# A change to a kernel

A Trainium2 kernel in raw Bass. Each change is traced through the code before it is run; then its result is given, and at the end why.

## The inputs

From the reference program:

~~~python
kernel_name = 'mk_prb_d1_jaxref_r8_4c4b40'
~~~

The reference program's inputs, by name, type and shape:

~~~text
L0_attn_hidden: float32 [1, 2048, 128]
L0_attn_norm1_w: float32 [128]
L0_attn_norm2_w: float32 [128]
L0_attn_g_wq: float32 [128, 128]
L0_attn_g_kv_down: float32 [128, 32]
L0_attn_g_k_up: float32 [32, 32]
L0_attn_g_v_up: float32 [32, 32]
L0_attn_g_wo: float32 [128, 128]
L0_attn_l_wq: float32 [128, 128]
L0_attn_l_wk: float32 [128, 32]
L0_attn_l_wv: float32 [128, 32]
L0_attn_l_wo: float32 [128, 128]
L0_ffn_w_gate: float32 [352, 128]
L0_ffn_w_up: float32 [352, 128]
L0_ffn_w_down: float32 [128, 352]
~~~

## The kernel

This version passes the check below. Parts that the changes do not touch are left out, as marked.

~~~python
from contextlib import ExitStack
import numpy as np
import concourse.bass as bass
from concourse import mybir
ALU = mybir.AluOpType
ACT = mybir.ActivationFunctionType
AX_X = mybir.AxisListType.X
F32 = mybir.dt.float32
F16 = mybir.dt.float16
I32 = mybir.dt.int32
P = 128
S = 2048
D = 128
NH, NKV, HD = 16, 4, 8
GH = NH // NKV
LAT = 32
WIN = 32
FF = 352
CH = 512
NC = S // CH
CT = CH // P
NT = S // P
QC = NH * HD
KC = NKV * HD
SLOT = 4 * HD
QW = P - WIN
NW = CH // QW + 1
LQ = CH - (NW - 1) * QW
QB = 16
RPT = 88
QK_SCALE = 64.0
EXP_SCALE = float(1.0 / (QK_SCALE * QK_SCALE * np.sqrt(np.float32(HD))))
# ... lines 33 to 158 stand in the diff
    for item in SCHEDULE:
        job_of[item] = jobs
        jobs += n_jobs(item)
# ... lines 162 to 167 stand in the diff
    x_v = x.rearrange("a (c t p) d -> c p (a t) d", c=NC, p=P)
    out_v = out.rearrange("a (c t p) d -> c p (a t) d", c=NC, p=P)
    with ExitStack() as ctx:
        def sb(name, shape, dt=F32):
            return ctx.enter_context(nc.sbuf_tensor(name, shape, dt))
        def psum(name, shape, dt=F32):
            return ctx.enter_context(nc.psum_tensor(name, shape, dt))
        def sem(name):
            return ctx.enter_context(nc.semaphore(name))
        scores = psum("scores", [P, GH, CH])
        o_acc = psum("o_acc", [P, 2, CH])
        scratch = psum("scratch", [P, 2, CH])
        x_sb = sb("x_sb", [P, NT, D])
        xn = sb("xn", [P, NT, D])
        x1 = sb("x1", [P, CT, D])
        y = sb("y", [P, CT, D])
        rope_sb = sb("rope_sb", [P, 2, NT, 2 * HD])
        ident = sb("ident", [P, P])
        ident16 = sb("ident16", [P, P], F16)
        wq_raw = {"global": sb("g_wq_raw", [P, QC]), "local": sb("l_wq_raw", [P, QC])}
# ... lines 188 to 191 left out
        nw = {"global": sb("n1w", [P, 1]), "local": sb("n2w", [P, 1])}
        w_qkv = {"global": sb("g_wqkv", [P, QC + 2 * KC]), "local": sb("l_wqkv", [P, QC + 2 * KC])}
        wo_sb = {"global": sb("g_wo_sb", [P, D]), "local": sb("l_wo_sb", [P, D])}
# ... lines 195 to 209 stand in the diff
        nu = sb("nu", [P, CT * (NH + NKV)])
        halves = {"global": 2, "local": 1}
        q_T = [sb(f"q_T{g}", [P, CH], F16) for g in range(NKV)]
        q_pad = {k: sb(f"q_pad_{k}", [P, halves[k], NH, CH], F16) for k in ("global", "local")}
        KT = {k: [sb(f"KT_{k}{g}", [P, S if k == "global" else WIN + CH], F16) for g in range(NKV)]
              for k in ("global", "local")}
        V = {"global": sb("Vg", [P, NT, NKV, 32]), "local": sb("Vl", [P, NW, NKV, 32])}
        probs = sb("probs", [P, NP_SLOTS, GH, CH])
        o_sb = sb("o_sb", [P, 2, CH])
        rden = sb("rden", [P, CT * GH])
        att = {"global": sb("att_g", [P, CT, D]), "local": sb("att_l", [P, CT, D])}
        attT = sb("attT", [P, CH])
        wgu_raw = sb("wgu_raw", [RPT, 2 * FF // RPT, D])
        wd_raw = sb("wd_raw", [P, FF])
        wguT = sb("wguT", [P, 2 * FF])
# ... lines 225 to 237 stand in the diff
        ffn_w_loaded = sem("ffn_w_loaded")
        y_stored = sem("y_stored")
        consts_ready = sem("consts_ready")
        pool_done = sem("pool_done")
        dve_done = sem("dve_done")
        scratch_ready = sem("scratch_ready")
        scratch_emptied = sem("scratch_emptied")
        scores_ready = sem("scores_ready")
        exp_done = sem("exp_done")
        masked = sem("masked")
# ... lines 248 to 260 stand in the diff
        def _(sp):
            sp.dma_start(x_sb[:, 0:CT, :], x_v[0]).then_inc(x_loaded[0], 16)
            sp.dma_start(kvd_raw[:], g_kv_down).then_inc(attn_w_loaded, 16)
            sp.dma_start(kvup[:, 0:KC], g_k_up).then_inc(attn_w_loaded, 16)
            sp.dma_start(kvup[:, KC:2 * KC], g_v_up).then_inc(attn_w_loaded, 16)
# ... lines 266 to 295 left out
            def order(ins):
                n[0] += 1
                ins.then_inc(pool_done, 1)
                pool.wait_ge(pool_done, n[0])
# ... lines 300 to 338 left out
        def _(act):
            act.dma_start(rope_sb[:], rope_tables).then_inc(rope_loaded, 16)
            act.dma_start(wq_raw["local"][:], l_wq).then_inc(attn_w_loaded, 16)
            act.dma_start(wkv_raw[:, 0:KC], l_wk).then_inc(attn_w_loaded, 16)
# ... lines 343 to 348 stand in the diff
                    s = STEPS[n]
                    off = max(0, P * (s["kb"] - CT * s["c"])) if s["kind"] == "global" else 0
                    for pair in range(2):
                        act.wait_ge(scores_ready, 2 * n + pair + 1)
                        if n >= NP_SLOTS and pair == 0:
                            act.wait_ge(pv_done, n - NP_SLOTS + 1)
# ... lines 355 to 370 stand in the diff
            pe.wait_ge(consts_ready, 1)
            for item in SCHEDULE:
# ... lines 373 to 408 left out
                elif kind == "stack":
# ... lines 410 to 415 left out
                    for t in range(CT):
                        mm = nc.tensor.transpose(b[:, CH + P * t:CH + P * (t + 1)],
                                                 k_rep[:, t * NKV + g, :, :], ident16[:])
                    mm.then_inc(scratch_ready, 1)
                elif kind == "qk":
# ... lines 421 to 427 stand in the diff
                        if n >= 1:
                            pe.wait_ge(exp_done, 2 * n - 1 + pair)
                        if k == "global":
                            off = max(0, P * (kb - CT * c))
                            for i in (2 * pair, 2 * pair + 1):
                                mm = nc.tensor.matmul(scores[:, i, off:CH], KT[k][g][:, P * kb:P * (kb + 1)],
# ... lines 434 to 474 left out
                elif kind == "wo_turn":
                    _, k, c = item
                    b = claim(j)
                    emptied(("o_turn", group_at[(k, c, NKV - 1)]))
                    for t in range(CT):
                        mm = nc.tensor.transpose(b[:, P * t:P * (t + 1)], att[k][:, t, :], ident[:])
                    mm.then_inc(scratch_ready, 1)
                elif kind == "wo":
                    _, k, c = item
                    b = claim(j)
                    emptied(("wo_turn", k, c))
                    for t in range(CT):
# ... lines 487 to 493 stand in the diff
                        pe.wait_ge(wq_ready, m + 1)
                        for a in range(nblk):
                            mm = nc.tensor.transpose(b[:, RPT * a:RPT * (a + 1)], wgu_raw[:, nblk * m + a, :],
                                                     ident[0:RPT, 0:RPT])
                        mm.then_inc(scratch_ready, 1)
                    b = claim(j + 2)
                    pe.wait_ge(wq_ready, 3)
                    for a in range(3):
# ... lines 502 to 508 stand in the diff
                        mm = nc.tensor.transpose(b[:, P * t:P * (t + 1)], xq[:, t, :], ident[:])
# ... lines 510 to 534 stand in the diff
            count = [0]
            def order(ins):
                count[0] += 1
# ... lines 538 to 545 stand in the diff
                    order(v.tensor_tensor(t, b, b, ALU.mult))
                    order(v.scalar_tensor_tensor(u, t, -0.5, a, ALU.mult, ALU.mult))
                    order(v.scalar_tensor_tensor(b, u, 1.5, b, ALU.add, ALU.mult))
# ... lines 549 to 555 stand in the diff
                    return ap.rearrange("p (b k) -> p b k", k=1).to_broadcast([parts, nb, QB])
                order(v.tensor_reduce(amax, blocks(src), AX_X, ALU.max, apply_absolute_value=True))
                order(v.tensor_scalar(sc, amax, 1.0 / 6.0, 1e-12, ALU.mult, ALU.max))
                order(v.reciprocal(ri, sc))
                order(v.tensor_scalar(ri, ri, 1.0 - 2.0 ** -24, None, ALU.mult))
                order(v.tensor_tensor(blocks(a), blocks(src), wide(ri), ALU.mult))
                order(v.tensor_scalar(c.bitcast(I32), a.bitcast(I32), 0x7F800000, None, ALU.bitwise_and))
                order(v.tensor_scalar(c, c, 1.0, 1.5 * 2.0 ** 22, ALU.max, ALU.mult))
                order(v.tensor_tensor(a, a, c, ALU.add))
                order(v.tensor_tensor(a, a, c, ALU.subtract))
                return v.tensor_tensor(blocks(dst), blocks(a), wide(sc), ALU.mult)
            def job(j):
                dve.wait_ge(scratch_ready, j + 1)
                return scratch[:, j % 2, :]
# ... lines 570 to 573 left out
            def along(ap, n):
                return ap.rearrange("p (t a) -> p t a", a=1).to_broadcast([P, ap.shape[1], n])
            for item in SCHEDULE:
# ... lines 577 to 579 left out
                if kind == "weights":
# ... lines 581 to 585 left out
                    v.tensor_scalar(paired(g_w[:, 0:QC]), heads(wq_raw["global"][:]), n1, None, ALU.mult)
                    v.tensor_scalar(paired(l_w[:, 0:QC]), heads(wq_raw["local"][:]), n2, None, ALU.mult)
# ... lines 588 to 591 left out
                    v.tensor_scalar(g_w[:, QC + KC:QC + 2 * KC], b[:, KC:2 * KC], n1, None,
                                    ALU.mult).then_inc(scratch_emptied, 1)
# ... lines 594 to 620 stand in the diff
                    b = job(j)
                    if k == "local" and c:
                        order(v.tensor_copy(xT[k][:, 0:WIN], xT[k][:, CH:CH + WIN]))
                    v.tensor_copy(xTc, b).then_inc(scratch_emptied, 1)
                elif kind == "proj":
                    _, k, c = item
                    width = QC + 2 * KC if k == "global" else QC + KC
                    for half in range(2):
                        b = job(j + half)[:, 0:2 * width].rearrange("p (t n) -> p t n", n=width)
                        last = v.tensor_copy(raw[:, 2 * half:2 * half + 2, :], b[:, :, 0:QC + KC])
# ... lines 631 to 643 left out
                    dve.wait_ge(scratch_emptied, j + n_jobs(item))
                elif kind == "rope":
                    _, k, c = item
                    if k == "global" and c == 0:
# ... lines 648 to 685 stand in the diff
                    v.tensor_copy(k_rep[:], k_stack[:].rearrange("p (n a) s -> p n a s", a=1).to_broadcast(
                        [P, CT * NKV, GH, SLOT])).then_inc(tok_ready, 1)
# ... lines 688 to 716 stand in the diff
                    _, k, c = item
                    b = job(j).rearrange("p (t d) -> p t d", d=D)
                    if k == "global":
                        v.tensor_tensor(x1[:], xn[:, CT * c:CT * (c + 1), :], b, ALU.add).then_inc(scratch_emptied, 1)
                        dve.wait_ge(scratch_emptied, j + 1)
                    else:
                        v.tensor_tensor(y[:], x1[:], b, ALU.add).then_inc(scratch_emptied, 1)
                        dve.wait_ge(scratch_emptied, j + 1)
                elif kind == "final":
# ... lines 726 to 732 stand in the diff
                        flat = wgu_raw[:, nblk * m:nblk * (m + 1), :].rearrange("p a d -> p (a d)")
# ... lines 734 to 739 stand in the diff
                    tail = FF - 2 * P
                    v.tensor_copy(wdT[:, 0:2, :], b[:, 0:2, :])
                    v.tensor_copy(wdT[0:tail, 2, :], b[0:tail, 2, :]).then_inc(scratch_emptied, 1)
                elif kind == "quant_x":
                    c = item[1]
# ... lines 745 to 773 stand in the diff
def rope_constants():
    tables = np.zeros((P, 2, NT, 2 * HD), np.float32)
# ... lines 776 to 794 left out
~~~

## The check

Each version is built for the chip and then run in the instruction-level simulator with its race detector on. The run must end, and the outputs must be finite and agree with the reference within bounds. A version can fail by a data race, a semaphore race, a deadlock, NaN or inf, wrong values, a read of memory that it has not written, or a refusal by the build. The simulator fills memory that was never written with NaN and refuses most reads of bytes that still belong to an earlier tile.

## Change 1, to the kernel above

~~~diff
--- before.py
+++ after.py
@@ -33,126 +33,164 @@
 LN_EPS, RMS_EPS = 1e-5, 1e-6
 NP_SLOTS = 4
 PV_LAG = 2
-FFN_TILES = [[], [0, 1, 2], [3, 4, 5, 6, 7], [8, 9, 10, 11, 12, 13], [14, 15]]
+STEP = 4
+COST = {"weights": (1, 4), "norm": (0, 8), "turn_x": (1, 2), "proj": (4, 4), "rope": (0, 18), "stack": (1, 2),
+        "o_turn": (1, 2), "wo_turn": (1, 2), "wo": (2, 3), "quant_w": (0, 18), "turn_w": (2, 3),
+        "quant_x": (0, 11), "turn_xq": (1, 2), "gate_up": (5, 4), "quant_h": (0, 13), "turn_h": (2, 4),
+        "down": (4, 2), "final": (0, 2)}
+DVE_AHEAD = 30
+FFN_PAIRS = [0, 1, 2, 4, 1]
+JOBS = {"weights": 2, "turn_x": 1, "proj": 2, "stack": 1, "o_turn": 1, "wo_turn": 1, "wo": 1,
+        "turn_w": 3, "turn_xq": 1, "gate_up": 2, "turn_h": 2, "down": 1}
+def n_jobs(item):
+    return JOBS.get(item[0], 0) + (item[:2] == ("proj", "local"))
 def window(w):
     if w < NW - 1:
         return QW * w, QW * w, QW
     return WIN + CH - P, CH - LQ, LQ
-def plan():
-    schedule, steps, groups = [], [], []
-    state = {"pending": [], "delayed": []}
-    def emit(*item):
-        schedule.append(item)
-    def finish_step(n):
-        emit("pv", n)
-        if steps[n]["last"]:
-            g = steps[n]["group"]
-            while state["delayed"] and state["delayed"][0][1][1] <= g - 2:
-                emit(*state["delayed"].pop(0)[1])
-            emit("o_copy", g)
-            state["delayed"].append([2, ("o_turn", g)])
-    def tick():
-        for d in state["delayed"]:
-            d[0] -= 1
-        while state["delayed"] and state["delayed"][0][0] <= 0:
-            emit(*state["delayed"].pop(0)[1])
-    def step(kind, c, g, kb, last):
+def prep(kind, c):
+    return [("norm", kind, c), ("turn_x", kind, c), ("proj", kind, c), ("rope", kind, c)] + [
+        ("stack", kind, c, g) for g in range(NKV)]
+def ffn(u):
+    first = [("quant_x", 2 * u // CT), ("turn_xq", 2 * u // CT)] if 2 * u % CT == 0 else []
+    return first + [("gate_up", 2 * u), ("gate_up", 2 * u + 1), ("quant_h", u), ("turn_h", u), ("down", u)]
+class Plan:
+    def __init__(self):
+        self.schedule, self.steps, self.groups = [], [], []
+        self.pending, self.copies, self.turns = [], [], []
+        self.pe = self.dve = 0
+        self.emptied = [0, 0]
+        self.ready = {}
+        self.done = set()
+        self.make()
+    def emit(self, item, chain=None):
+        self.schedule.append(item)
+        self.done.add(item)
+        pe, dve = COST.get(item[0], (0, 0))
+        if item[0] in COST:
+            self.pe += pe
+            self.dve = max(self.dve, self.pe) + dve
+            self.emptied += [self.dve] * n_jobs(item)
+            self.ready[chain] = self.dve + 1
+    def fits(self, item, chain):
+        return (self.ready.get(chain, 0) <= self.pe and self.dve - self.pe < DVE_AHEAD
+                and (not n_jobs(item) or self.emptied[-2] <= self.pe + 1))
+    def finish_step(self, n):
+        self.emit(("pv", n))
+        if self.steps[n]["last"]:
+            self.copies.append((len(self.steps), self.steps[n]["group"]))
+    def copy(self, now=False):
+        while self.copies and (now or self.copies[0][0] < len(self.steps)):
+            g = self.copies.pop(0)[1]
+            while self.turns and self.turns[0] <= g - 2:
+                self.emit(("o_turn", self.turns.pop(0)), "turns")
+            self.emit(("o_copy", g))
+            self.turns.append(g)
+            self.ready["turns"] = max(self.ready.get("turns", 0), self.pe + STEP)
+    def step(self, kind, c, g, kb, last):
         if kb == 0:
-            groups.append((kind, c, g))
-        n = len(steps)
-        steps.append(dict(kind=kind, c=c, g=g, kb=kb, last=last, group=len(groups) - 1,
-                          masked=kind == "local" or kb >= CT * c))
-        emit("qk", n)
-        state["pending"].append(n)
-        if len(state["pending"]) > PV_LAG:
-            finish_step(state["pending"].pop(0))
-        tick()
-    def flush():
-        while state["pending"]:
-            finish_step(state["pending"].pop(0))
-        while state["delayed"]:
-            emit(*state["delayed"].pop(0)[1])
-    def prep(kind, c):
-        return [("norm", kind, c), ("turn_x", kind, c), ("proj", kind, c), ("rope", kind, c)] + [
-            ("stack", kind, c, g) for g in range(NKV)]
-    def ffn_run(tiles):
-        out = []
-        for i in range(len(tiles) + 2):
-            if i < len(tiles):
-                t = tiles[i]
-                out += ([("quant_x", t // CT)] if t % CT == 0 else []) + [("gate_up", t)]
-            if i >= 2:
-                out.append(("down", tiles[i - 2]))
-                if tiles[i - 2] % CT == CT - 1:
-                    out.append(("ffn_end", tiles[i - 2] // CT))
-            if 1 <= i <= len(tiles):
-                out.append(("turn_h", tiles[i - 1]))
-        return out
-    def merge(a, b):
-        out, j = [], 0
-        for i, x in enumerate(a):
-            out.append(x)
-            while j < len(b) and j * len(a) < (i + 1) * len(b):
-                out.append(b[j])
-                j += 1
-        return out + b[j:]
-    def wo(kind, c):
-        return [("wo_turn", kind, c), ("wo", kind, c)]
-    def ordered(c):
-        if c == 0:
-            p = prep("global", 1)
-            return [p[:3], p[3:4], p[4:], [("ffn_weights",)]]
-        tiles = FFN_TILES[c]
-        n = len(tiles) // 3
-        f = [ffn_run(tiles[:n]), ffn_run(tiles[n:2 * n]), ffn_run(tiles[2 * n:])]
-        p, q = prep("local", c - 1), prep("global", c + 1) if c + 1 < NC else []
-        return [merge(wo("global", c - 1) + p[:3], f[0]), p[3:], merge(q, f[1]),
-                f[2][:len(f[2]) // 2] + wo("local", c - 1) + f[2][len(f[2]) // 2:]]
-    for x in [("weights",)] + prep("global", 0):
-        emit(*x)
-    for c in range(NC):
-        fill = ordered(c)
+            self.groups.append((kind, c, g))
+        n = len(self.steps)
+        self.steps.append(dict(kind=kind, c=c, g=g, kb=kb, last=last, group=len(self.groups) - 1,
+                               masked=kind == "local" or kb >= CT * c))
+        self.copy()
+        self.emit(("qk", n))
+        self.pending.append(n)
+        if len(self.pending) > PV_LAG:
+            self.finish_step(self.pending.pop(0))
+        self.pe += STEP
+    def flush(self):
+        while self.pending:
+            self.finish_step(self.pending.pop(0))
+            self.copy(now=True)
+        while self.turns:
+            self.emit(("o_turn", self.turns.pop(0)), "turns")
+    def can(self, item):
+        if item[0] == "wo_turn":
+            g = (item[1], item[2], NKV - 1)
+            return g in self.groups and ("o_turn", self.groups.index(g)) in self.done
+        if item[0] == "locals":
+            return ("stack", "local", item[1], NKV - 1) in self.done
+        if item[:2] == ("norm", "local") and item[2]:
+            return ("local", item[2] - 1, NKV - 1) in self.groups
+        if item[:2] == ("wo", "global") and item[2]:
+            return ("wo", "local", item[2] - 1) in self.done
+        if item[:2] == ("wo", "local") and item[2]:
+            return ("final", item[2] - 1) in self.done
+        return True
+    def fill(self, chains, force=False):
+        while self.turns and (force or self.fits(("o_turn",), "turns")):
+            self.emit(("o_turn", self.turns.pop(0)), "turns")
+        again = True
+        while again:
+            again = False
+            for name, items in chains.items():
+                if items and items[0][0] != "locals" and self.can(items[0]) and (force or self.fits(items[0], name)):
+                    item = items.pop(0)
+                    self.emit(item, name)
+                    again = True
+                    self.maybe_final(item)
+                    break
+    def maybe_final(self, item):
+        for c in range(NC):
+            if ("final", c) not in self.done and {("wo", "local", c), ("down", (CT * c + CT) // 2 - 1)} <= self.done:
+                self.emit(("final", c), "final")
+    def make(self):
+        for x in [("weights",)] + prep("global", 0):
+            self.emit(x, "main")
+        pairs = iter(range(NT // 2))
+        chains = {"locals": [], "main": [], "ffn": [("quant_w",), ("turn_w",)]}
+        for c in range(NC):
+            if c:
+                chains["main"] += [("wo_turn", "global", c - 1), ("wo", "global", c - 1)] + prep("local", c - 1)
+                chains["locals"] += [("locals", c - 1, g) for g in range(NKV)] + [
+                    ("wo_turn", "local", c - 1), ("wo", "local", c - 1)]
+            if c + 1 < NC:
+                chains["main"] += prep("global", c + 1)
+            for _ in range(FFN_PAIRS[c]):
+                chains["ffn"] += ffn(next(pairs))
+            for g in range(NKV):
+                n = CT * (c + 1)
+                for kb in range(n):
+                    self.step("global", c, g, kb, kb == n - 1)
+                    self.fill(chains)
+                loc = chains["locals"]
+                for _ in range(2):
+                    if loc and loc[0][0] == "locals" and self.can(loc[0]):
+                        _, lc, lg = loc.pop(0)
+                        self.step("local", lc, lg, 0, True)
+                        self.fill(chains)
+            if c + 1 < NC:
+                left = {"main": chains["main"]}
+                self.fill(left, force=True)
+        c = NC - 1
+        self.flush()
+        while chains["locals"] and chains["locals"][0][0] == "locals":
+            _, lc, lg = chains["locals"].pop(0)
+            self.step("local", lc, lg, 0, True)
+            self.fill(chains)
+        self.flush()
+        for x in [("wo_turn", "global", c), ("wo", "global", c)]:
+            self.emit(x, "main")
+        for _ in range(FFN_PAIRS[NC]):
+            chains["ffn"] += ffn(next(pairs))
+        assert next(pairs, None) is None
+        for x in prep("local", c):
+            self.emit(x, "main")
+            self.pe = max(self.pe, self.ready["main"])
+            self.fill({"locals": chains["locals"], "ffn": chains["ffn"]})
         for g in range(NKV):
-            n, f, j = CT * (c + 1), fill[g], 0
-            for kb in range(n):
-                step("global", c, g, kb, kb == n - 1)
-                lead = min(PV_LAG + 2, n - 1)
-                while kb >= lead and j < len(f) and (j < (kb - lead + 1) * len(f) / max(1, n - lead) or kb == n - 1):
-                    emit(*f[j])
-                    j += 1
-            if c and g in (1, 2):
-                for lg in (2 * g - 2, 2 * g - 1):
-                    step("local", c - 1, lg, 0, True)
-    flush()
-    c = NC - 1
-    f = ffn_run(FFN_TILES[NC])
-    for x in wo("global", c) + merge(prep("local", c), f[:len(f) // 2]):
-        emit(*x)
-    rest = f[len(f) // 2:]
-    for g in range(NKV):
-        step("local", c, g, 0, True)
-        for x in rest[len(rest) * g // NKV:len(rest) * (g + 1) // NKV]:
-            emit(*x)
-    flush()
-    for x in wo("local", c):
-        emit(*x)
-    ended = {}
-    result = []
-    for x in schedule:
-        result += [x] if x[0] != "ffn_end" else []
-        if x[0] == "ffn_end" or (x[0] == "wo" and x[1] == "local"):
-            ch = x[1] if x[0] == "ffn_end" else x[2]
-            ended[ch] = ended.get(ch, 0) + 1
-            if ended[ch] == 2:
-                result.append(("final", ch))
-    return result, steps, groups
-JOBS = {"weights": 2, "turn_x": 1, "proj": 2, "stack": 1, "o_turn": 1, "wo_turn": 1, "wo": 1,
-        "ffn_weights": 3, "quant_x": 1, "gate_up": 2, "turn_h": 1, "down": 1}
+            self.step("local", c, g, 0, True)
+            self.fill({"ffn": chains["ffn"]})
+        self.fill({"locals": chains["locals"], "ffn": chains["ffn"]}, force=True)
+        self.flush()
+        for x in [("wo_turn", "local", c), ("wo", "local", c)]:
+            self.emit(x, "main")
+            self.maybe_final(x)
 def build(nc, x, norm1_w, norm2_w, g_wq, g_kv_down, g_k_up, g_v_up, g_wo, l_wq, l_wk, l_wv, l_wo,
           w_gate, w_up, w_down, rope_tables, out):
-    SCHEDULE, STEPS, GROUPS = plan()
-    def n_jobs(item):
-        return JOBS.get(item[0], 0) + (item[:2] == ("proj", "local"))
+    plan = Plan()
+    SCHEDULE, STEPS, GROUPS = plan.schedule, plan.steps, plan.groups
     job_of, jobs = {}, 0
     nth = {}
     seen = {}
@@ -162,6 +200,7 @@
         nth[item] = seen.get(item[0], 0)
         seen[item[0]] = nth[item] + 1
     masked_before = [sum(s["masked"] for s in STEPS[:n + 1]) for n in range(len(STEPS))]
+    stack_job = {job_of[i]: nth[i] + 1 for i in SCHEDULE if i[0] == "stack"}
     PREPS = [item[1:3] for item in SCHEDULE if item[0] == "norm"]
     last_step = {s["group"]: n for n, s in enumerate(STEPS) if s["last"]}
     group_at = {g: G for G, g in enumerate(GROUPS)}
@@ -195,15 +234,16 @@
         xr = sb("xr", [P, CT, D])
         xT = {"global": sb("xTg", [P, CH]), "local": sb("xTl", [P, WIN + CH])}
         raw = sb("raw", [P, CT, QC + KC])
-        rot_a = sb("rot_a", [P, CT, QC + KC])
-        rot_b = sb("rot_b", [P, CT, QC + KC])
-        q_tok = sb("q_tok", [P, CT * NH, HD])
-        k_tok = sb("k_tok", [P, CT * NKV, HD])
+        tmp = [sb(f"tmp{i}", [P, 2 * FF]) for i in range(2)]
+        rot_a, rot_b = (t[:, 0:CT * (QC + KC)].rearrange("p (t n) -> p t n", t=CT) for t in tmp)
+        q_tok = tmp[1][:, 0:CT * QC].rearrange("p (n d) -> p n d", d=HD)
+        k_tok = tmp[1][:, CT * QC:CT * (QC + KC)].rearrange("p (n d) -> p n d", d=HD)
         q_stack = sb("q_stack", [P, CT * NH, SLOT], F16)
         k_stack = sb("k_stack", [P, CT * NKV, SLOT], F16)
         k_rep = sb("k_rep", [P, CT * NKV, GH, SLOT], F16)
-        stats = sb("stats", [P, CT, 6])
-        mv = sb("mv", [P, CT, 2])
+        stats = sb("stats", [P, NT, 6])
+        mv = sb("mv", [P, NT, 2])
+        rs = sb("rs", [P, 2, NT])
         nx = sb("nx", [P, CT * (NH + NKV)])
         ny = sb("ny", [P, CT * (NH + NKV)])
         nt_ = sb("nt_", [P, CT * (NH + NKV)])
@@ -225,13 +265,12 @@
         wdT = sb("wdT", [P, 3, D])
         xq = sb("xq", [P, CT, D])
         xqT = sb("xqT", [P, CH])
-        e_gate = sb("e_gate", [P, 2, FF])
-        h = sb("h", [P, FF])
+        t_gate = sb("t_gate", [P, 2, FF])
+        h = sb("h", [P, 2 * FF])
         h2 = sb("h2", [P, FF])
-        hq = sb("hq", [P, 2, FF])
-        hqT = sb("hqT", [P, 3, P])
-        qn = [sb(f"qn{i}", [P, CT * D]) for i in range(2)]
-        qs = [sb(f"qs{i}", [P, CT * D // QB]) for i in range(3)]
+        hq = sb("hq", [P, 2, 2 * FF])
+        hqT = sb("hqT", [P, 2, 3, P])
+        qs = [sb(f"qs{i}", [P, 2 * FF // QB]) for i in range(3)]
         x_loaded = [sem(f"x_loaded{c}") for c in range(NC)]
         attn_w_loaded = sem("attn_w_loaded")
         rope_loaded = sem("rope_loaded")
@@ -248,13 +287,15 @@
         pv_done = sem("pv_done")
         o_copied = sem("o_copied")
         xr_ready = sem("xr_ready")
+        k_copied = sem("k_copied")
+        act_done = sem("act_done")
         q_spread = {k: [sem(f"q_spread_{k}{g}") for g in range(NKV)] for k in ("global", "local")}
         pads_zero = sem("pads_zero")
         tok_ready = sem("tok_ready")
         y_ready = sem("y_ready")
         wq_ready = sem("wq_ready")
         xq_ready = sem("xq_ready")
-        gate_exp = sem("gate_exp")
+        gate_tanh = sem("gate_tanh")
         hq_ready = sem("hq_ready")
         block = ctx.enter_context(nc.Block())
         @block.sync
@@ -343,6 +384,7 @@
             act.dma_start(wkv_raw[:, KC:2 * KC], l_wv).then_inc(attn_w_loaded, 16)
             act.dma_start(wo_sb["global"][:], g_wo).then_inc(attn_w_loaded, 16)
             act.dma_start(wo_sb["local"][:], l_wo).then_inc(attn_w_loaded, 16)
+            halo = 0
             for item in SCHEDULE:
                 if item[0] == "qk":
                     n = item[1]
@@ -355,16 +397,34 @@
                         nc.scalar.activation(probs[:, n % NP_SLOTS, 2 * pair:2 * pair + 2, off:CH],
                                              scores[:, 2 * pair:2 * pair + 2, off:CH],
                                              ACT.Exp, scale=EXP_SCALE).then_inc(exp_done, 1)
+                elif item[0] == "stack":
+                    _, k, c, g = item
+                    act.wait_ge(scratch_ready, job_of[item] + 1)
+                    b = scratch[:, job_of[item] % 2, :].bitcast(F16)
+                    k_at = CH * c if k == "global" else WIN
+                    if k == "local" and c:
+                        halo += 1
+                        nc.scalar.copy(KT[k][g][:, 0:WIN], KT[k][g][:, CH:CH + WIN]).then_inc(act_done, 1)
+                        act.wait_ge(act_done, halo)
+                    nc.scalar.copy(KT[k][g][:, k_at:k_at + CH], b[:, CH:2 * CH]).then_inc(k_copied, 1)
+                elif item[0] == "o_copy":
+                    G = item[1]
+                    act.wait_ge(pv_done, last_step[G] + 1)
+                    if G >= 2:
+                        act.wait_ge(scratch_ready, job_of[("o_turn", G - 2)] + 1)
+                    nc.scalar.copy(o_sb[:, G % 2, :], o_acc[:, G % 2, :]).then_inc(o_copied, 1)
                 elif item[0] == "gate_up":
                     t, j = nth[item], job_of[item]
                     act.wait_ge(scratch_ready, j + 1)
-                    nc.scalar.activation(e_gate[:, t % 2, :], scratch[:, j % 2, 0:FF], ACT.Exp,
-                                         scale=-1.0).then_inc(gate_exp, 1)
+                    nc.scalar.activation(t_gate[:, t % 2, :], scratch[:, j % 2, 0:FF], ACT.Tanh,
+                                         scale=0.5).then_inc(gate_tanh, 1)
         @block.tensor
         def _(pe):
             def claim(j):
                 if j >= 2:
                     pe.wait_ge(scratch_emptied, j - 1)
+                    if j - 2 in stack_job:
+                        pe.wait_ge(k_copied, stack_job[j - 2])
                 return scratch[:, j % 2, :]
             def emptied(item):
                 pe.wait_ge(scratch_emptied, job_of[item] + n_jobs(item))
@@ -421,7 +481,7 @@
                     n = item[1]
                     s = STEPS[n]
                     k, c, g, kb = s["kind"], s["c"], s["g"], s["kb"]
-                    emptied(("stack", k, c, g))
+                    pe.wait_ge(k_copied, nth[("stack", k, c, g)] + 1)
                     pe.wait_ge(q_spread[k][g], 16 * GH * (c + 1))
                     q = q_pad[k][:, c % halves[k]]
                     for pair in range(2):
@@ -487,7 +547,7 @@
                         mm = nc.tensor.matmul(b[:, P * t:P * (t + 1)], attT[:, P * t:P * (t + 1)], wo_sb[k][:],
                                               start=True, stop=True)
                     mm.then_inc(scratch_ready, 1)
-                elif kind == "ffn_weights":
+                elif kind == "turn_w":
                     nblk = FF // RPT
                     for m in range(2):
                         b = claim(j + m)
@@ -502,7 +562,7 @@
                         m = min(P, FF - P * a)
                         mm = nc.tensor.transpose(b[0:m, P * a:P * (a + 1)], wd_raw[:, P * a:P * a + m], ident[:])
                     mm.then_inc(scratch_ready, 1)
-                elif kind == "quant_x":
+                elif kind == "turn_xq":
                     b = claim(j)
                     pe.wait_ge(xq_ready, nth[item] + 1)
                     for t in range(CT):
@@ -510,25 +570,30 @@
                     mm.then_inc(scratch_ready, 1)
                 elif kind == "gate_up":
                     t = item[1]
-                    emptied(("ffn_weights",))
-                    emptied(("quant_x", t // CT))
+                    emptied(("turn_w",))
+                    emptied(("turn_xq", t // CT))
                     for m in range(2):
                         b = claim(j + m)
                         nc.tensor.matmul(b[:, 0:FF], xqT[:, P * (t % CT):P * (t % CT + 1)], wguT[:, FF * m:FF * (m + 1)],
                                          start=True, stop=True).then_inc(scratch_ready, 1)
                 elif kind == "turn_h":
-                    b = claim(j)
-                    pe.wait_ge(hq_ready, nth[item] + 1)
-                    for a in range(3):
-                        m = min(P, FF - P * a)
-                        mm = nc.tensor.transpose(b[0:m, P * a:P * (a + 1)], hq[:, nth[item] % 2, P * a:P * a + m], ident[:])
-                    mm.then_inc(scratch_ready, 1)
+                    u = item[1]
+                    for i in range(2):
+                        b = claim(j + i)
+                        pe.wait_ge(hq_ready, u + 1)
+                        for a in range(3):
+                            m = min(P, FF - P * a)
+                            mm = nc.tensor.transpose(b[0:m, P * a:P * (a + 1)],
+                                                     hq[:, u % 2, FF * i + P * a:FF * i + P * a + m], ident[:])
+                        mm.then_inc(scratch_ready, 1)
                 elif kind == "down":
                     b = claim(j)
                     emptied(("turn_h", item[1]))
-                    for a in range(3):
-                        m = min(P, FF - P * a)
-                        mm = nc.tensor.matmul(b[:, 0:D], hqT[0:m, a, :], wdT[0:m, a, :], start=a == 0, stop=a == 2)
+                    for i in range(2):
+                        for a in range(3):
+                            m = min(P, FF - P * a)
+                            mm = nc.tensor.matmul(b[:, D * i:D * (i + 1)], hqT[0:m, i, a, :], wdT[0:m, a, :],
+                                                  start=a == 0, stop=a == 2)
                     mm.then_inc(scratch_ready, 1)
         @block.vector
         def _(dve):
@@ -538,8 +603,9 @@
                 ins.then_inc(dve_done, 1)
                 dve.wait_ge(dve_done, count[0])
             v = nc.vector
-            def rsqrt(n):
-                a, b, t, u = nx[:, 0:n], ny[:, 0:n], nt_[:, 0:n], nu[:, 0:n]
+            def rsqrt(b, a):
+                n = a.shape[1]
+                t, u = nt_[:, 0:n], nu[:, 0:n]
                 order(v.tensor_scalar(t.bitcast(I32), a.bitcast(I32), 1, None, ALU.logical_shift_right))
                 order(v.tensor_scalar(b.bitcast(I32), t.bitcast(I32), -1.0, float(0x5F3759DF), ALU.mult, ALU.add))
                 for _ in range(3):
@@ -549,7 +615,7 @@
             def fp4(dst, src, parts, n):
                 nb = n // QB
                 amax, sc, ri = (q[0:parts, 0:nb] for q in qs)
-                a, c = qn[0][0:parts, 0:n], qn[1][0:parts, 0:n]
+                a, c = tmp[0][0:parts, 0:n], tmp[1][0:parts, 0:n]
                 def blocks(ap):
                     return ap.rearrange("p (b k) -> p b k", k=QB)
                 def wide(ap):
@@ -594,27 +660,37 @@
                 elif kind == "norm":
                     _, k, c = item
                     if k == "global":
-                        dve.wait_ge(x_loaded[c], 16)
-                        for t in range(CT):
-                            last = v.bn_stats(stats[:, t, :], x_sb[:, CT * c + t, :])
-                        order(last)
-                        for t in range(CT):
-                            last = v.bn_aggr(mv[:, t, :], stats[:, t, :])
-                        order(last)
-                        order(v.tensor_scalar(nx[:, 0:CT], mv[:, :, 1], LN_EPS, None, ALU.add))
-                        rsqrt(CT)
-                        for t in range(CT):
-                            last = v.tensor_scalar(xn[:, CT * c + t, :], x_sb[:, CT * c + t, :], mv[:, t, 0:1],
-                                                   ny[:, t:t + 1], ALU.subtract, ALU.mult)
-                        order(last)
-                        src = xn[:, CT * c:CT * (c + 1), :]
+                        if c < 2:
+                            tiles = range(CT) if c == 0 else range(CT, NT)
+                            for t in tiles:
+                                if t % CT == 0:
+                                    dve.wait_ge(x_loaded[t // CT], 16)
+                                last = v.bn_stats(stats[:, t, :], x_sb[:, t, :])
+                            order(last)
+                            for t in tiles:
+                                last = v.bn_aggr(mv[:, t, :], stats[:, t, :])
+                            order(last)
+                            n = len(tiles)
+                            var = mv[:, tiles[0]:tiles[-1] + 1, 1]
+                            v.tensor_scalar(nx[:, 0:n], var, LN_EPS, None, ALU.add)
+                            order(v.tensor_scalar(nx[:, n:2 * n], var, 1.0 + RMS_EPS, RMS_EPS * LN_EPS,
+                                                  ALU.mult, ALU.add))
+                            rsqrt(ny[:, 0:2 * n], nx[:, 0:2 * n])
+                            order(v.tensor_copy(rs[:, :, tiles[0]:tiles[-1] + 1],
+                                                ny[:, 0:2 * n].rearrange("p (a t) -> p a t", a=2)))
+                        for i, t in enumerate(range(CT * c, CT * (c + 1))):
+                            v.tensor_scalar(xr[:, i, :], x_sb[:, t, :], mv[:, t, 0:1], rs[:, 1, t:t + 1],
+                                            ALU.subtract, ALU.mult)
+                            last = v.tensor_scalar(xn[:, t, :], x_sb[:, t, :], mv[:, t, 0:1], rs[:, 0, t:t + 1],
+                                                   ALU.subtract, ALU.mult)
+                        last.then_inc(xr_ready, 1)
                     else:
-                        src = x1[:]
-                    order(v.tensor_tensor(rot_a[:, :, 0:D], src, src, ALU.mult))
-                    order(v.tensor_reduce(nu[:, 0:CT], rot_a[:, :, 0:D], AX_X, ALU.add))
-                    order(v.tensor_scalar(nx[:, 0:CT], nu[:, 0:CT], 1.0 / D, RMS_EPS, ALU.mult, ALU.add))
-                    rsqrt(CT)
-                    v.tensor_tensor(xr[:], src, along(ny[:, 0:CT], D), ALU.mult).then_inc(xr_ready, 1)
+                        order(v.tensor_tensor(rot_a[:, :, 0:D], x1[:], x1[:], ALU.mult))
+                        order(v.tensor_reduce(nu[:, 0:CT], rot_a[:, :, 0:D], AX_X, ALU.add))
+                        order(v.tensor_scalar(nx[:, 0:CT], nu[:, 0:CT], 1.0 / D, RMS_EPS, ALU.mult, ALU.add))
+                        rsqrt(ny[:, 0:CT], nx[:, 0:CT])
+                        v.tensor_tensor(xr[:], x1[:], along(ny[:, 0:CT], D), ALU.mult).then_inc(xr_ready, 1)
+                    dve.wait_ge(xr_ready, nth[item] + 1)
                 elif kind == "turn_x":
                     _, k, c = item
                     xTc = xT[k][:] if k == "global" else xT[k][:, WIN:WIN + CH]
@@ -648,38 +724,34 @@
                         dve.wait_ge(rope_loaded, 16)
                     nhk, half = NH + NKV, HD // 2
                     raw_h = raw[:].rearrange("p t (h d) -> p (t h) d", d=HD)
-                    a_h = rot_a[:].rearrange("p t (h d) -> p (t h) d", d=HD)
+                    a_h = rot_a.rearrange("p t (h d) -> p (t h) d", d=HD)
                     order(v.tensor_tensor(a_h, raw_h, raw_h, ALU.mult))
                     order(v.tensor_reduce(nu[:], a_h, AX_X, ALU.add))
                     order(v.tensor_scalar(nx[:], nu[:], 1.0 / (HD * QK_SCALE ** 2), RMS_EPS / QK_SCALE ** 2,
                                           ALU.mult, ALU.add))
-                    rsqrt(CT * nhk)
+                    rsqrt(ny[:], nx[:])
                     table = rope_sb[:, ("global", "local").index(k), CT * c:CT * (c + 1), :]
-                    for t in range(CT):
-                        rt = raw[:, t, :].rearrange("p (h d) -> p h d", d=HD)
-                        at = rot_a[:, t, :].rearrange("p (h d) -> p h d", d=HD)
-                        bt = rot_b[:, t, :].rearrange("p (h d) -> p h d", d=HD)
-                        def all_heads(lo, hi):
-                            return table[:, t:t + 1, lo:hi].to_broadcast([P, nhk, hi - lo])
-                        v.tensor_tensor(at, rt, all_heads(0, HD), ALU.mult)
-                        v.tensor_tensor(bt[:, :, 0:half], rt[:, :, half:HD], all_heads(HD, HD + half), ALU.mult)
-                        last = v.tensor_tensor(bt[:, :, half:HD], rt[:, :, 0:half], all_heads(HD + half, 2 * HD),
-                                               ALU.mult)
-                    order(last)
-                    order(v.tensor_tensor(rot_a[:], rot_a[:], rot_b[:], ALU.add))
-                    rn = ny[:].rearrange("p (t h) -> p t h", h=nhk)
-                    for t in range(CT):
-                        at = rot_a[:, t, :].rearrange("p (h d) -> p h d", d=HD)
-                        v.tensor_tensor(q_tok[:, NH * t:NH * (t + 1), :], at[:, 0:NH, :],
-                                        along(rn[:, t, 0:NH], HD), ALU.mult)
-                        last = v.tensor_tensor(k_tok[:, NKV * t:NKV * (t + 1), :], at[:, NH:, :],
-                                               along(rn[:, t, NH:], HD), ALU.mult)
-                    order(last)
+                    def by_head(ap):
+                        return ap.rearrange("p t (h d) -> p t h d", d=HD)
+                    def all_heads(lo, hi):
+                        return table[:, :, lo:hi].rearrange("p t (a d) -> p t a d", a=1).to_broadcast(
+                            [P, CT, nhk, hi - lo])
+                    rt, at, bt = by_head(raw[:]), by_head(rot_a), by_head(rot_b)
+                    v.tensor_tensor(at, rt, all_heads(0, HD), ALU.mult)
+                    v.tensor_tensor(bt[:, :, :, 0:half], rt[:, :, :, half:HD], all_heads(HD, HD + half), ALU.mult)
+                    order(v.tensor_tensor(bt[:, :, :, half:HD], rt[:, :, :, 0:half], all_heads(HD + half, 2 * HD),
+                                          ALU.mult))
+                    order(v.tensor_tensor(rot_a, rot_a, rot_b, ALU.add))
+                    rn = ny[:].rearrange("p (t h a) -> p t h a", h=nhk, a=1)
+                    v.tensor_tensor(q_tok.rearrange("p (t h) d -> p t h d", h=NH), at[:, :, 0:NH, :],
+                                    rn[:, :, 0:NH].to_broadcast([P, CT, NH, HD]), ALU.mult)
+                    order(v.tensor_tensor(k_tok.rearrange("p (t h) d -> p t h d", h=NKV), at[:, :, NH:, :],
+                                          rn[:, :, NH:].to_broadcast([P, CT, NKV, HD]), ALU.mult))
                     slot = [slice(HD * i, HD * (i + 1)) for i in range(4)]
-                    v.tensor_copy(q_stack[:, :, slot[0]], q_tok[:])
-                    order(v.tensor_copy(k_stack[:, :, slot[0]], k_tok[:]))
-                    v.tensor_tensor(q_stack[:, :, slot[2]], q_tok[:], q_stack[:, :, slot[0]], ALU.subtract)
-                    order(v.tensor_tensor(k_stack[:, :, slot[1]], k_tok[:], k_stack[:, :, slot[0]], ALU.subtract))
+                    v.tensor_copy(q_stack[:, :, slot[0]], q_tok)
+                    order(v.tensor_copy(k_stack[:, :, slot[0]], k_tok))
+                    v.tensor_tensor(q_stack[:, :, slot[2]], q_tok, q_stack[:, :, slot[0]], ALU.subtract)
+                    order(v.tensor_tensor(k_stack[:, :, slot[1]], k_tok, k_stack[:, :, slot[0]], ALU.subtract))
                     v.tensor_copy(q_stack[:, :, slot[1]], q_stack[:, :, slot[0]])
                     v.tensor_copy(q_stack[:, :, slot[3]], q_stack[:, :, slot[2]])
                     order(v.tensor_copy(k_stack[:, :, 2 * HD:4 * HD], k_stack[:, :, 0:2 * HD]))
@@ -688,29 +760,20 @@
                 elif kind == "stack":
                     _, k, c, g = item
                     b = job(j).bitcast(F16)
-                    k_at = CH * c if k == "global" else WIN
-                    if k == "local" and c:
-                        order(v.tensor_copy(KT[k][g][:, 0:WIN], KT[k][g][:, CH:CH + WIN]))
                     p_of = nth[item] // NKV
                     if p_of:
                         k_b, c_b = PREPS[p_of - 1]
                         dve.wait_ge(q_spread[k_b][g], 16 * GH * (c_b + 1))
-                    v.tensor_copy(q_T[g][:], b[:, 0:CH])
-                    v.tensor_copy(KT[k][g][:, k_at:k_at + CH],
-                                  b[:, CH:2 * CH]).then_inc(scratch_emptied, 1)
-                elif kind == "o_copy":
-                    G = item[1]
-                    dve.wait_ge(pv_done, last_step[G] + 1)
-                    v.tensor_copy(o_sb[:, G % 2, :], o_acc[:, G % 2, :]).then_inc(o_copied, 1)
+                    v.tensor_copy(q_T[g][:], b[:, 0:CH]).then_inc(scratch_emptied, 1)
                 elif kind == "o_turn":
                     k, c, g = GROUPS[item[1]]
                     b = job(j).rearrange("p (h r) -> p h r", r=32)
                     order(v.reciprocal(rden[:].rearrange("p (h a) -> p h a", a=1), b[:, :, HD:HD + 1]))
-                    for t in range(CT):
-                        last = v.tensor_tensor(
-                            att[k][:, t, GH * HD * g:GH * HD * (g + 1)].rearrange("p (h d) -> p h d", d=HD),
-                            b[:, GH * t:GH * (t + 1), 0:HD], along(rden[:, GH * t:GH * (t + 1)], HD), ALU.mult)
-                    last.then_inc(scratch_emptied, 1)
+                    v.tensor_tensor(
+                        att[k][:, :, GH * HD * g:GH * HD * (g + 1)].rearrange("p t (h d) -> p t h d", d=HD),
+                        b[:, :, 0:HD].rearrange("p (t h) d -> p t h d", h=GH),
+                        rden[:].rearrange("p (t h a) -> p t h a", h=GH, a=1).to_broadcast([P, CT, GH, HD]),
+                        ALU.mult).then_inc(scratch_emptied, 1)
                 elif kind == "wo_turn":
                     v.tensor_copy(attT[:], job(j)).then_inc(scratch_emptied, 1)
                 elif kind == "wo":
@@ -726,7 +789,7 @@
                     c = item[1]
                     v.tensor_tensor(x_sb[:, CT * c:CT * (c + 1), :], y[:], x_sb[:, CT * c:CT * (c + 1), :],
                                     ALU.add).then_inc(y_ready, 1)
-                elif kind == "ffn_weights":
+                elif kind == "quant_w":
                     dve.wait_ge(ffn_w_loaded, 48)
                     nblk = FF // RPT
                     for m in range(2):
@@ -734,6 +797,8 @@
                         fp4(flat, flat, RPT, nblk * D).then_inc(wq_ready, 1)
                         dve.wait_ge(wq_ready, m + 1)
                     fp4(wd_raw[:], wd_raw[:], P, FF).then_inc(wq_ready, 1)
+                    dve.wait_ge(wq_ready, 3)
+                elif kind == "turn_w":
                     for m in range(2):
                         v.tensor_copy(wguT[:, FF * m:FF * (m + 1)], job(j + m)[:, 0:FF]).then_inc(scratch_emptied, 1)
                     b = job(j + 2).rearrange("p (a d) -> p a d", d=D)
@@ -745,29 +810,38 @@
                     fp4(xq[:].rearrange("p t d -> p (t d)"),
                         xn[:, CT * c:CT * (c + 1), :].rearrange("p t d -> p (t d)"), P, CT * D).then_inc(xq_ready, 1)
                     dve.wait_ge(xq_ready, nth[item] + 1)
+                elif kind == "turn_xq":
                     v.tensor_copy(xqT[:], job(j)).then_inc(scratch_emptied, 1)
                 elif kind == "gate_up":
                     t = item[1]
-                    i = nth[item]
-                    dve.wait_ge(gate_exp, i + 1)
-                    e = e_gate[:, i % 2, :]
-                    order(v.tensor_scalar(h2[:], e, 1.0, None, ALU.add))
-                    order(v.reciprocal(h[:], h2[:]))
-                    v.tensor_tensor(h2[:], h[:], job(j)[:, 0:FF], ALU.mult).then_inc(scratch_emptied, 1)
+                    dve.wait_ge(gate_tanh, t + 1)
+                    v.scalar_tensor_tensor(h2[:], t_gate[:, t % 2, :], 1.0, job(j)[:, 0:FF], ALU.add,
+                                           ALU.mult).then_inc(scratch_emptied, 1)
                     dve.wait_ge(scratch_emptied, j + 1)
-                    v.tensor_tensor(h[:], h2[:], job(j + 1)[:, 0:FF], ALU.mult).then_inc(scratch_emptied, 1)
-                    dve.wait_ge(scratch_emptied, j + 2)
-                    fp4(hq[:, i % 2, :], h[:], P, FF).then_inc(hq_ready, 1)
-                    dve.wait_ge(hq_ready, i + 1)
+                    v.scalar_tensor_tensor(h[:, FF * (t % 2):FF * (t % 2 + 1)], h2[:], 0.5, job(j + 1)[:, 0:FF],
+                                           ALU.mult, ALU.mult).then_inc(scratch_emptied, 1)
+                elif kind == "quant_h":
+                    u = item[1]
+                    dve.wait_ge(scratch_emptied, j)
+                    fp4(hq[:, u % 2, :], h[:], P, 2 * FF).then_inc(hq_ready, 1)
+                    dve.wait_ge(hq_ready, u + 1)
                 elif kind == "turn_h":
-                    b = job(j).rearrange("p (a d) -> p a d", d=P)
                     tail = FF - 2 * P
-                    v.tensor_copy(hqT[:, 0:2, :], b[:, 0:2, :])
-                    v.tensor_copy(hqT[0:tail, 2, :], b[0:tail, 2, :]).then_inc(scratch_emptied, 1)
+                    for i in range(2):
+                        b = job(j + i).rearrange("p (a d) -> p a d", d=P)
+                        v.tensor_copy(hqT[:, i, 0:2, :], b[:, 0:2, :])
+                        v.tensor_copy(hqT[0:tail, i, 2, :], b[0:tail, 2, :]).then_inc(scratch_emptied, 1)
                 elif kind == "down":
-                    t = item[1]
-                    v.tensor_tensor(x_sb[:, t, :], x_sb[:, t, :], job(j)[:, 0:D], ALU.add).then_inc(scratch_emptied, 1)
+                    u = item[1]
+                    b = job(j)[:, 0:2 * D].rearrange("p (t d) -> p t d", d=D)
+                    v.tensor_tensor(x_sb[:, 2 * u:2 * u + 2, :], x_sb[:, 2 * u:2 * u + 2, :], b,
+                                    ALU.add).then_inc(scratch_emptied, 1)
                     dve.wait_ge(scratch_emptied, j + 1)
+                elif kind == "final":
+                    c = item[1]
+                    v.tensor_tensor(x_sb[:, CT * c:CT * (c + 1), :], y[:], x_sb[:, CT * c:CT * (c + 1), :],
+                                    ALU.add).then_inc(y_ready, 1)
+                    dve.wait_ge(y_ready, nth[item] + 1)
 INS = ["L0_attn_hidden", "L0_attn_norm1_w", "L0_attn_norm2_w", "L0_attn_g_wq", "L0_attn_g_kv_down",
        "L0_attn_g_k_up", "L0_attn_g_v_up", "L0_attn_g_wo", "L0_attn_l_wq", "L0_attn_l_wk", "L0_attn_l_wv",
        "L0_attn_l_wo", "L0_ffn_w_gate", "L0_ffn_w_up", "L0_ffn_w_down"]
~~~

### Trace

1. Hunks in order.
 - `plan()` becomes class `Plan`, with modelled clocks `pe`/`dve`, three chains and gates in `can`.
 - `stack_job` is added.
 - `rot_a`, `rot_b`, `q_tok`, `k_tok` and the fp4 temporaries become views of `tmp[0..1]` [P,704]; `stats`/`mv` grow to NT and `rs` is new.
 - FFN buffers `t_gate`, `h`, `hq`, `hqT` cover pairs of tiles.
 - Semaphores `k_copied`, `act_done`, `gate_tanh` are new.
 - ACT takes the K copy of `stack`, the `o_copy`, and Tanh.
 - PE: `claim` also waits `k_copied`; `turn_h`/`down` handle pairs.
 - DVE: norm statistics are batched, rope and `o_turn` use 4-D patterns, gate math uses tanh, and a second `final` branch is added.

2. `tmp` overlay. `rot_b` and `q_tok` share `tmp[1]`, 640 of 704 columns. `order(v.tensor_tensor(rot_a, rot_a, rot_b, ALU.add))` completes before `q_tok` is written. fp4 with n=704 fills `tmp` exactly and `qs` has 44 columns. Each fp4 call is followed by a wait (`wq_ready`, `xq_ready`, `hq_ready`). Closed.

3. Norm algebra. `rs[:,1]` is rsqrt(var(1+R)+R·L), and xn·rsqrt(mean(xn²)+R) equals (x−m) times that. `nx` holds 2n = 24 columns of 80. Chunk 1 computes tiles 4..15 after waiting each `x_loaded`. Closed.

4. Tanh. 0.5·(1+tanh(g/2))·g·up is SiLU times up. `t_gate[:, t % 2]` is rewritten only after `scratch_ready` of the new gate job, whose claim requires `scratch_emptied` past tile t−2. Closed.

5. `stack`. ACT reads `b[:, CH:2*CH]` and DVE reads `b[:, 0:CH]` of one scratch bank, both after the same `scratch_ready`. Does anything order them? No line does. The Trainium skill's PSUM page says two engines in one bank and quadrant collide, reads against reads included. The bytes are disjoint and only read, so no data hazard follows; whether the check counts it is not printed. Reuse is covered: `claim` waits both `scratch_emptied` and `k_copied` for job j−2. This stays a possible fault.

6. `o_copy` on ACT waits `pv_done` and, for G≥2, `scratch_ready` of `o_turn` G−2. `copy()` emits that turn first. No forward wait appears. In `down`, group i=0 finishes before i=1 starts, on disjoint columns, so the cleared bits do no harm. The second `final` branch is unreachable, because the earlier `elif kind == "final"` matches first.

7. Single buffers shared between chains. `attT` is one [P, CH] tile: `v.tensor_copy(attT[:], job(j))` in every `wo_turn`, read in `wo` through `attT[:, P * t:P * (t + 1)]`. The old `wo()` kept the two adjacent apart from merged FFN items. Now global pairs sit in "main" and local pairs in "locals". Can another `wo_turn` land between a `wo_turn` and its `wo`? `can` makes `wo` global c wait for `wo` local c−1, yet its `wo_turn` waits only for its own last `o_turn`. So the order of groups decides, and the planner has to be run.

8. Planner, chunk 0. After the opening prep: pe 10, dve 45, main ready 46. `quant_w` goes at pe 18 (dve 63). `o_turn` 0 goes at 42, norm g1 at 47 (dve 73), `o_turn` 1 and `turn_w` at 67, `o_turn` 2 and `turn_x` at 78. The forced rest ends at pe 88, dve 114, main ready 115.

9. Chunk 1 (steps 17 on). `quant_x` goes at pe 92 (dve 125). `o_turn` 3 must wait for emptied 112, so it goes at pe 112. `wo_turn` g0 goes at 117, `wo` g0 at 131, gate 0, then norm l0 (dve 150). `o_turn` 4 and gate 1 go at 142, `turn_x` l0 at 156, `proj` l0 at 161 (dve 176, ready 177). Step 32 ends g=1 at pe 173, and rope l0 has not yet been emitted. Rope goes at 177 (ready 196), and the four stacks at about 199, 205, 210 and 215, the last within step 40, the end of g=2.

10. Hence `("stack","local",0,3)` is done only at the end of g=2. The two-step loop there emits locals (0,0) and (0,1), and locals (0,2) and (0,3) come after g=3. `groups` therefore runs: 6 = global 1 g2, 7 and 8 = local 0 g0 and g1, 9 = global 1 g3, 10 and 11 = local 0 g2 and g3. Chunk 1 has 32 global steps, 17..40 and 43..50, with locals at 41, 42, 51 and 52. g=1 ended eight steps before the last stack.

11. Rest of chunk 1. Rope g2 goes at pe 244 (ready 265). Two stacks fall in steps 51 and 52 and two are forced: pe 276, dve 280, main ready 281, emptied[-2] 278.

12. Start of chunk 2, step 53. Step 50 closed group 9 and its pv came at step 52, so `o_copy` 9 precedes this step's qk and turns ready is 280. After the step pe is 280. `o_turn` 9 fits (278 ≤ 281), giving pe 281, dve 283. Now "locals" has `wo_turn` local 0 at its head; `can` refuses it, since pv of group 11 is not emitted until step 54. "main" has `wo_turn` global 1: group 9 is turned, ready 281 ≤ 281 and emptied 280 ≤ 282, so it is emitted. `wo` global 1 is then refused, because `("wo","local",0)` is not in `done`.

13. The only way forward is `o_turn` 10 and 11, `wo_turn` local 0, `wo` local 0, then `wo` global 1. DVE's `wo_turn` local 0 overwrites `attT` before the global product reads it. PE's `emptied(("wo_turn", k, c))` for global 1 is already satisfied, so nothing catches this. `wo` global 1 multiplies local chunk 0's transposed attention by the global `wo`, and `x1` for chunk 1 is finite but wrong. Every access is ordered by `scratch_ready`/`scratch_emptied`, so it is no race, and `attT` is fully written, so no NaN arises.

14. Weighing. The `attT` overwrite is fixed in the emitted schedule and so certain on every run. It corrupts chunk 1's residual path and its local attention, far beyond rounding. The ACT/DVE shared-bank read in step 5 is the competing possibility if simultaneous reads are reported. The forecast is a run that ends with finite, wrong values.

Verdict before the run: it gives wrong values (chance of passing: 6 in 100).

### Result

The version failed with a data race.

~~~text
PsumBankConflict: PSUM bank conflict (core 0): Activation READ(scratch) and the earlier DVE READ(scratch) both use PSUM bank 7, partitions 0-31, and nothing orders them: the earlier instruction is DVE instruction #73 and engine Activation is only synchronized with DVE instructions through #72.
Prior Instruction I-5951 : DVE TensorCopy wait:S[scratch_ready]>=6 out=[dt.float16@q_T0_set:[[512, 128], [1, 512]]] in=[dt.float16@scratch_set+1024:[[2048, 128], [1, 512]]]  update:S[scratch_emptied]++1
Current Instruction I-537 : ACT TensorCopy wait:S[scratch_ready]>=6 out=[dt.float16@KT_global0_set:[[2048, 128], [1, 512]]] in=[dt.float16@scratch_set+1536:[[2048, 128], [1, 512]]]  update:S[k_copied]++1
~~~

## Trying a fix

Step 5 found this fault: `q_T0` and `KT_global0` are copied from bank 7 after `scratch_ready` >= 6, and Activation knows DVE only through #72, not #73. DVE should wait for `k_copied`, as `gate_up` waits for `gate_tanh`. For steps 7 to 13, separate `attT` tiles are added as well.

~~~diff
--- before.py
+++ after.py
@@ -259,5 +259,5 @@
         rden = sb("rden", [P, CT * GH])
         att = {"global": sb("att_g", [P, CT, D]), "local": sb("att_l", [P, CT, D])}
-        attT = sb("attT", [P, CH])
+        attT = {k: sb(f"attT_{k}", [P, CH]) for k in ("global", "local")}
         wgu_raw = sb("wgu_raw", [RPT, 2 * FF // RPT, D])
         wd_raw = sb("wd_raw", [P, FF])
@@ -545,5 +545,5 @@
                     emptied(("wo_turn", k, c))
                     for t in range(CT):
-                        mm = nc.tensor.matmul(b[:, P * t:P * (t + 1)], attT[:, P * t:P * (t + 1)], wo_sb[k][:],
+                        mm = nc.tensor.matmul(b[:, P * t:P * (t + 1)], attT[k][:, P * t:P * (t + 1)], wo_sb[k][:],
                                               start=True, stop=True)
                     mm.then_inc(scratch_ready, 1)
@@ -765,4 +765,5 @@
                         k_b, c_b = PREPS[p_of - 1]
                         dve.wait_ge(q_spread[k_b][g], 16 * GH * (c_b + 1))
+                    dve.wait_ge(k_copied, nth[item] + 1)
                     v.tensor_copy(q_T[g][:], b[:, 0:CH]).then_inc(scratch_emptied, 1)
                 elif kind == "o_turn":
@@ -776,5 +777,5 @@
                         ALU.mult).then_inc(scratch_emptied, 1)
                 elif kind == "wo_turn":
-                    v.tensor_copy(attT[:], job(j)).then_inc(scratch_emptied, 1)
+                    v.tensor_copy(attT[item[1]][:], job(j)).then_inc(scratch_emptied, 1)
                 elif kind == "wo":
                     _, k, c = item
~~~

The DVE read now follows the ACT read of the same job, and ACT waits only on work earlier in the schedule, so no cycle should arise. `nth` counts stacks in the order in which `k_copied` rises. The second `attT` tile costs 2 KiB per partition and keeps the emitted order, so `att_g` is still turned early. Left-out waits, such as those around `V` and `o_acc`, could still hide a fault under the new schedule. A pass is more likely than not. Chance of passing: 69 in 100.

The patched version was refused by the build.

~~~text
AssertionError: ran out of SBUF while allocating tensor hqT (dt.float32[128, 2, 3, 128]); need 3072B, have 2144B (base=227200, top=229344)
  line 867, in kernel: build(nc, *args, out)
  line 272, in build: hqT = sb("hqT", [P, 2, 3, P])
  line 211, in sb: return ctx.enter_context(nc.sbuf_tensor(name, shape, dt))
~~~

### A second try, on top of the first

The run does not test the first cause: the build stopped before simulation, because the patch fell short on space. `sb("attT_local", ...)` added CH * 4 = 2048 bytes per partition. `hqT` needs 2 * 3 * 128 * 4 = 3072 bytes and 2144 are left; without the extra tile 4192 would be, enough for it and for the three `qs` tiles of 176 bytes. This repair is to keep local data out of the global `attT` without new memory. `att["local"]` holds the same CT * D = 512 columns. DVE copies the local turn only after `scratch_ready`, when PE has read all of it, so the transposed data can replace it in place. The next local `o_turn` needs `stack`, behind `norm` local and the next global `wo`, which `can` holds until the previous local `wo` is emitted.

~~~diff
--- before.py
+++ after.py
@@ -259,5 +259,5 @@
         rden = sb("rden", [P, CT * GH])
         att = {"global": sb("att_g", [P, CT, D]), "local": sb("att_l", [P, CT, D])}
-        attT = {k: sb(f"attT_{k}", [P, CH]) for k in ("global", "local")}
+        attT = {"global": sb("attT", [P, CH])[:], "local": att["local"][:].rearrange("p t d -> p (t d)")}
         wgu_raw = sb("wgu_raw", [RPT, 2 * FF // RPT, D])
         wd_raw = sb("wd_raw", [P, FF])
@@ -777,5 +777,5 @@
                         ALU.mult).then_inc(scratch_emptied, 1)
                 elif kind == "wo_turn":
-                    v.tensor_copy(attT[item[1]][:], job(j)).then_inc(scratch_emptied, 1)
+                    v.tensor_copy(attT[item[1]], job(j)).then_inc(scratch_emptied, 1)
                 elif kind == "wo":
                     _, k, c = item
~~~

The SBUF total returns to that of the version which reached the simulator. The local copy into `att["local"]` follows PE's transposes through `scratch_ready`, and PE's product follows the copy through `scratch_emptied`. The schedule is unchanged. The new risk is a later local `o_turn` overwriting the tile early; the chunk 3 tail emits its global `wo` without `can`, but local chunk 2 should be finished by then. The `k_copied` wait is still untested, and left-out waits may hide another fault. Chance of passing: 70 in 100.

The patched version passed the check.

The run confirms that the two stack reads are now ordered and that the build fits SBUF; the patched version was not run on a chip. This is a cure. It gives up the overlap of the ACT and DVE copies of one stack job. It leaves the `k_copied` wait in `claim` redundant, which could go with `stack_job`. The `attT` hunks were never tested alone, so the passing run does not prove that they were needed.

## Why change 1 failed

The Trainium skill's PSUM page gives the deciding rule, and the message applies it: two engines may not use one bank and quadrant with nothing ordering them, even when both only read and the columns are disjoint. Before the change DVE made both copies on its own queue, so no second engine read the slot. On hardware the copies can go wrong if the reads overlap: the page measured ScalarE and VectorE reads raising `PSUM_COLLISION`, mostly with wrong data.

The trace in hindsight. Step 5 found the pair and the bank rule but discounted it with "The bytes are disjoint and only read, so no data hazard follows". That conclusion is false: the page it cited says that colliding reads mostly return wrong data. The check's printed list names a data race but not a PSUM bank conflict, so the doubt over what the check counts was fair; the result reports the conflict as a data race.

Step 14 then ranked wrongly. The stack conflict is unordered on every build and stands in the opening prep, long before a second `wo_turn`.

The `attT` overwrite of steps 7 to 13 is likely a real second fault, but no run shows it: the first run stopped before it, and the patched version removes it together with the stack conflict by turning local data inside `att["local"]`. Step 8's values recount correctly through `turn_w` at 67; the later planner clocks were not recounted here.

To carry over. When one engine's evacuation of a PSUM slot is divided between ScalarE and VectorE, check that a wait or a chain of waits orders the two reads of that bank and quadrant. The same holds for any two of TensorE, ScalarE and VectorE there, whether they read or write. Disjoint columns and read-only access do not make it safe.
